# A change to a kernel

A Trainium2 kernel in raw Bass. Each change is traced through the code before it is run; then its result is given, and at the end why.

## The inputs

The reference program's inputs, by name, type and shape:

~~~text
x: float32 [1, 128, 128]
ctx_768: float32 [1, 2048, 96]
mask_BxS2_bk0: bool [1, 2048]
mask_BxS2_bf1: bool [1, 2048]
L0_xattn_Wq: float32 [128, 1024]
L0_xattn_Wk: float32 [96, 1024]
L0_xattn_Wv: float32 [96, 1024]
L0_xattn_Wo: float32 [1024, 128]
L0_xattn_bo: float32 [128]
L0_attn_Wa_w: float32 [32, 128]
L0_attn_Wa_b: float32 [32]
L0_attn_B_w: float32 [32, 128]
L0_attn_C_w: float32 [128, 32]
L0_attn_D_w: float32 [128, 128]
L0_ffn_gate_w: float32 [128, 8]
L0_ffn_gate_b: float32 [8]
L0_ffn_w1: float32 [8, 128, 512]
L0_ffn_b1: float32 [8, 512]
L0_ffn_w2: float32 [8, 512, 128]
L0_ffn_b2: float32 [8, 128]
L1_xattn_Wq: float32 [128, 128]
L1_xattn_bq: float32 [128]
L1_xattn_Wk: float32 [96, 128]
L1_xattn_bk: float32 [128]
L1_xattn_Wv: float32 [96, 128]
L1_xattn_bv: float32 [128]
L1_xattn_Wo: float32 [128, 128]
L1_xattn_bo: float32 [128]
L1_attn_in_proj_w: float32 [512, 128]
L1_attn_conv_w: float32 [256, 4]
L1_attn_conv_b: float32 [256]
L1_attn_x_proj_w: float32 [33, 256]
L1_attn_A_log: float32 [256, 16]
L1_attn_D_param: float32 [256]
L1_attn_dt_w: float32 [256, 1]
L1_attn_dt_b: float32 [256]
L1_attn_out_w: float32 [128, 256]
L1_attn_ln_g: float32 [256]
L1_attn_ln_b: float32 [256]
L1_ffn_gate_w: float32 [64, 128]
L1_ffn_gate_bias: float32 [64]
L1_ffn_eg_w: float32 [64, 64, 128]
L1_ffn_eu_w: float32 [64, 64, 128]
L1_ffn_ed_w: float32 [64, 128, 64]
L1_ffn_sg_w: float32 [128, 128]
L1_ffn_su_w: float32 [128, 128]
L1_ffn_sd_w: float32 [128, 128]
L2_xattn_ln_x_g: float32 [96]
L2_xattn_ln_x_b: float32 [96]
L2_xattn_ln_l_g: float32 [128]
L2_xattn_ln_l_b: float32 [128]
L2_xattn_qn_g: float32 [64]
L2_xattn_kn_g: float32 [64]
L2_xattn_Wq: float32 [128, 128]
L2_xattn_Wkv: float32 [256, 96]
L2_xattn_Wlkv: float32 [256, 128]
L2_xattn_Wo: float32 [128, 128]
L2_xattn_bo: float32 [128]
L2_attn_Wq: float32 [128, 128]
L2_attn_bq: float32 [128]
L2_attn_Wk: float32 [128, 128]
L2_attn_bk: float32 [128]
L2_attn_Wv: float32 [128, 128]
L2_attn_bv: float32 [128]
L2_attn_Wo: float32 [128, 128]
L2_attn_bo: float32 [128]
L2_ffn_router_w: float32 [32, 128]
L2_ffn_expert_weights: float32 [32, 128, 128]
L3_xattn_Wq: float32 [128, 128]
L3_xattn_Wk: float32 [96, 128]
L3_xattn_Wv: float32 [96, 128]
L3_xattn_Wo: float32 [128, 128]
L3_attn_Wq: float32 [128, 128]
L3_attn_Wk: float32 [128, 128]
L3_attn_Wv: float32 [128, 128]
L3_ffn_kernel: bfloat16 [128, 128]
L3_ffn_input_scale: float32 [1]
L3_ffn_kernel_scale: float32 [1]
L3_ffn_bias: bfloat16 [128]
~~~

## The kernel

This version passes the check below. Parts that the changes do not touch are left out, as marked.

~~~python
from contextlib import ExitStack
import concourse.bass as bass
from concourse import mybir
F32 = mybir.dt.float32
F32R = mybir.dt.float32r
BF16 = mybir.dt.bfloat16
FP8 = mybir.dt.float8e4
U8 = mybir.dt.uint8
ALU = mybir.AluOpType
ACT = mybir.ActivationFunctionType
AX = mybir.AxisListType
T = 128
D = 128
C = 96
S = 2048
NC = S // 128
H = 16
# ... lines 18 to 21 left out
BIG = 1e30
# ... lines 23 to 48 left out
def perceiver(nc, a, out):
    ctx = ExitStack()
    with ctx:
        sems = {}
        def sem(name):
            if name not in sems:
                sems[name] = ctx.enter_context(nc.semaphore(name))
            return sems[name]
        def sb(name, shape, dt=F32):
            return ctx.enter_context(nc.sbuf_tensor(name, shape, dt))
# ... lines 59 to 64 left out
        w32 = sb("w32", [128, 8192])
        pbuf = sb("pbuf", [128, 3, 1024])
        ctxT = sb("ctxT", [128, S])
# ... lines 68 to 71 left out
        v3 = sb("v3", [128, NC, D])
        v1 = sb("v1", [128, NC, D])
        packs = {k: sb("pack_" + k, [128, lay[k][1]]) for k in ("ctx", "l0", "l1", "l2", "l3")}
        def w(key, name, rows=None):
            r, at, cols = lay[key][0][name]
            t = r32 if key == "x0" else packs[key]
            return t[0:r, at:at + cols]
# ... lines 79 to 82 left out
        ident = sb("ident", [128, 128])
        identb = sb("identb", [128, 128], BF16)
        ones = sb("ones", [128, 128])
        c96 = sb("c96", [128, C])
        c256 = sb("c256", [128, 128])
        half64 = sb("half64", [128, 128])
# ... lines 89 to 91 left out
        mh = sb("mh", [128, 2])
        eps = sb("eps", [128, 1])
# ... lines 94 to 99 left out
        nm = sb("nm", [128, H])
# ... lines 101 to 103 left out
        rec = sb("rec", [128, H])
# ... lines 105 to 108 left out
        att = sb("att", [128, 128])
# ... lines 110 to 117 left out
        sc1 = sb("sc1", [128, 1])
# ... lines 119 to 126 left out
        ps = ctx.enter_context(nc.psum_tensor("ps", [128, 4096], F32))
        def bank(i, n=1):
            return ps[:, 512 * i:512 * (i + n)]
        k_scr = nc.dram_tensor("k_scr", [2, 3, D, S], BF16, kind="Internal").ap()
# ... lines 131 to 134 left out
        def dve_then(ins):
            chain["dve"] += 1
            ins.then_inc(sem("dve_step"), 1)
            nc.vector.wait_ge(sem("dve_step"), chain["dve"])
        def act_then(ins):
            chain["act"] += 1
            ins.then_inc(sem("act_step"), 1)
            nc.scalar.wait_ge(sem("act_step"), chain["act"])
        def pool_then(ins):
            chain["pool"] += 1
# ... lines 145 to 150 stand in the diff
            V.wait_ge(sem("ln_stats"), k + 1)
            V.wait_ge(sem("ln_rstd"), k + 1)
# ... lines 153 to 159 stand in the diff
            act_then(A.activation(lnv[:, :], mv[:, 1:2], ACT.Ln, bias=eps[:, :]))
            A.activation(rstd[:, :], lnv[:, :], ACT.Exp, scale=-0.5).then_inc(sem("ln_rstd"), 1)
# ... lines 162 to 168 stand in the diff
            dve_then(V.max(top[:, :], lw[:, 0:width]))
            dve_then(V.memset(top2[:, :], SENT))
            dve_then(V.tensor_copy(top2[:, 0:k], top[:, 0:k]))
            dve_then(V.match_replace(lr[:, 0:width], top2[:, :], lw[:, 0:width], TAKEN))
            dve_then(V.tensor_tensor(dst, lr[:, 0:n], lw[:, 0:n], ALU.not_equal))
        def split_dve(src, t1, t2, part):
            dve_then(V.tensor_copy(part(0), src))
            dve_then(V.tensor_tensor(t1, src, part(0), ALU.subtract))
            dve_then(V.tensor_copy(part(1), t1))
            dve_then(V.tensor_tensor(t2, t1, part(1), ALU.subtract))
        def load(eng, dst, src, group):
            eng.dma_start(dst, src).then_inc(sem("d_" + group), 16)
        kreg = [w32, r32]
        kb = [4, 0]
        def kv_views(n):
            t = kreg[n]
            kt = t[:, 0:2048]
            res = t[:, 2048:4096]
            parts = t[:, 4096:7168].bitcast(BF16).rearrange("p (i s) -> p i s", i=3)
            return kt, res, parts
        def keys_pe(n):
            wk = w("ctx", "wk1") if n == 0 else w("l3", "wk")
# ... lines 191 to 202 stand in the diff
            if n == 0:
                A.activation(kt, bank(4, 4), ACT.Identity, bias=w("ctx", "bk1")).then_inc(sem("k_ev"), 1)
        def split_keys_pool(n):
            kt, res, parts = kv_views(n)
            G.wait_ge(sem("k_ev"), n + 1)
            pool_then(G.tensor_copy(parts[:, 0, :], kt))
            pool_then(G.tensor_tensor(res, kt, parts[:, 0, :], ALU.subtract))
            pool_then(G.tensor_copy(parts[:, 1, :], res))
            pool_then(G.tensor_tensor(kt, res, parts[:, 1, :], ALU.subtract))
            G.tensor_copy(parts[:, 2, :], kt).then_inc(sem("k_parts"), 1)
        def stack_keys_sync(n):
            _, _, parts = kv_views(n)
            sy = nc.sync
            sy.wait_ge(sem("k_parts"), n + 1)
            sy.dma_start(k_scr[n].rearrange("i p s -> p i s"), parts).then_inc(sem("d_kscr"), 16)
            sy.wait_ge(sem("d_kscr"), 16 * (n + 1))
            for r in range(9):
                src = k_scr[n, r % 3].rearrange("(h d) s -> d h s", h=H)
                if n == 1 and r == 0:
                    sy.wait_ge(sem("x2_done"), 1)
                sy.dma_start(KS[SHIFT + HD * r:SHIFT + HD * (r + 1), :, :], src).then_inc(sem("d_ks"), 16)
        def stack_queries_pe(n, j):
            PE.wait_ge(sem("q_parts"), n + 1)
            rows = slice(32 * j, 32 * j + 32)
# ... lines 227 to 265 left out
        def shift_pe(k, g):
            PE.wait_ge(sem("at_neg"), 4 * k + g + 1)
            if k == 0:
                PE.transpose(bank(4)[0:C + H, 0:128], nmx[:, :], ident[:, :]).then_inc(sem("at_negT"), 1)
# ... lines 270 to 295 left out
        def products_pe(k, b):
# ... lines 297 to 301 left out
            if k == 0:
                for hh in range(QH):
                    mm = PE.matmul(acc[:, 97 * hh:97 * hh + 97], p[:, 128 * hh:128 * hh + 128], ctx1[:, c, :],
                                   start=(c == 0 and hh == 0), stop=(c == NC - 1), skip_group_check=True)
            else:
                v = v1 if k == 1 else v3
                for t in range(4):
                    mm = PE.matmul(acc[32 * t:32 * t + 32, 0:256],
                                   v[:, c, 32 * g:32 * g + 32] if t < 2 else ones[:, 0:32],
                                   p[:, 256 * (t % 2):256 * (t % 2) + 256], start=(c == 0), stop=(c == NC - 1),
                                   tile_position=(0, 32 * t), skip_group_check=True)
            mm.then_inc(sem("at_pv"), 1)
        def core_pe(k, extra):
# ... lines 315 to 326 left out
            for b in range(NB):
                g, c = b // NC, b % NC
                if b + 1 < NB:
                    scores_pe(k, b + 1)
# ... lines 331 to 337 stand in the diff
                if g < 3 and c == 9:
                    shift_pe(k, g + 1)
# ... lines 340 to 342 left out
        def core_act(k):
            def clip_bound(g):
                A.wait_ge(sem("at_clipM"), g + 1)
                A.activation(E[:, 512 * g:512 * g + 512], bank(5), ACT.Identity, bias=nclamp[:, :])\
# ... lines 347 to 349 left out
            for b in range(NB):
                g, c = b // NC, b % NC
                p = P[b % PBUFS]
                if k == 1:
                    A.wait_ge(sem("at_clip"), b + 1)
                    A.activation(p, p, ACT.Exp).then_inc(sem("at_exp"), 1)
                    if g < 3 and c == 12:
                        clip_bound(g + 1)
                else:
# ... lines 359 to 361 left out
                    A.activation(p, bank(2 + b % 2), ACT.Exp).then_inc(sem("at_exp"), 1)
        def core_dve(k, extra):
# ... lines 364 to 390 left out
            def clip(b):
# ... lines 392 to 394 left out
                if b % NC == 0:
                    V.wait_ge(sem("at_clipE"), b // NC + 1)
# ... lines 397 to 399 left out
            def results(g):
                V.wait_ge(sem("at_pv"), NB * k + NC * (g + 1))
# ... lines 402 to 456 left out
        def narrow_dve(n):
# ... lines 458 to 470 left out
            if n == 0:
                dve_then(V.tensor_tensor(att[:, :], att[:, :], r1[:, :], ALU.mult))
                V.tensor_scalar(attT[:, :], att[:, :], w(key, "bv"), None, ALU.add).then_inc(sem("n_att"), 1)
            else:
                V.tensor_tensor(attT[:, :], att[:, :], r1[:, :], ALU.mult).then_inc(sem("n_att"), 1)
# ... lines 476 to 516 left out
        def x0_pe():
# ... lines 518 to 523 left out
            PE.wait_ge(sem("k_ev"), 1)
# ... lines 525 to 585 left out
        def rec_act():
# ... lines 587 to 590 left out
            A.wait_ge(sem("v_mm"), 1)
            A.activation(v1[:, :, :].rearrange("p c d -> p (c d)"), bank(3, 4), ACT.Copy).then_inc(sem("v_ev"), 1)
# ... lines 593 to 607 left out
        def moe0_pe():
            PE.wait_ge(sem("v_ev"), 1)
# ... lines 610 to 634 left out
            PE.transpose(bank(4)[0:8, 0:128], sel[:, 0:8], ident[:, :]).then_inc(sem("m0_selT"), 1)
# ... lines 636 to 647 left out
        def moe0_dve():
# ... lines 649 to 651 left out
            V.sem_inc(sem("m0_sel"), 1)
# ... lines 653 to 661 left out
        KR = ks_region
# ... lines 663 to 712 left out
        def mamba_act():
# ... lines 714 to 716 left out
            A.activation(negA[:, :], w("l1", "alog"), ACT.Exp).then_inc(sem("mb_act"), 1)
            A.wait_ge(sem("mb_conv"), 1)
            A.activation(t1, xc, ACT.Exp, scale=-1.0).then_inc(sem("mb_act"), 1)
            A.wait_ge(sem("mb_conv"), 2)
            act_then(A.activation(t2, t1, ACT.Exp))
            A.activation(t2, t2, ACT.Ln, bias=one[:, :]).then_inc(sem("mb_act"), 1)
            for c in range(2):
                A.wait_ge(sem("mb_conv"), 3 + c)
                A.activation(dA[:, c, :, :], dA[:, c, :, :], ACT.Exp).then_inc(sem("mb_act"), 1)
            A.wait_ge(sem("mb_mm"), 6)
            act_then(A.activation(r1[:, :], bank(1)[:, 0:128], ACT.Ln, bias=eps[:, :]))
            A.activation(r1[:, :], r1[:, :], ACT.Exp, scale=-0.5).then_inc(sem("mb_act"), 1)
        def mamba_dve():
# ... lines 730 to 742 left out
            V.sem_inc(sem("mb_conv"), 1)
# ... lines 744 to 758 left out
            V.sem_inc(sem("mb_conv"), 1)
# ... lines 760 to 762 left out
            V.sem_inc(sem("mb_dve"), 1)
# ... lines 764 to 786 left out
            V.sem_inc(sem("mb_dve"), 1)
# ... lines 788 to 801 left out
        def moe1_pe():
# ... lines 803 to 808 left out
            PE.transpose(bank(2)[:, 0:128], att[:, :], ident[:, :]).then_inc(sem("m1_combT"), 1)
# ... lines 810 to 827 left out
                mm.then_inc(sem("m1_down"), 1)
            for u in range(8):
# ... lines 830 to 837 stand in the diff
            A.activation(lr[:, 0:64], bank(6)[:, 128:192], ACT.Exp, scale=-1.0).then_inc(sem("m1_sig"), 1)
            A.wait_ge(sem("m1_up"), 1)
            A.activation(scr[:, 0:128], bank(0)[:, 0:128], ACT.Exp, scale=-1.0).then_inc(sem("m1_sig"), 1)
            for u in range(8):
                A.wait_ge(sem("m1_up"), u + 2)
                A.wait_ge(sem("m1_h"), u + 1)
# ... lines 844 to 849 stand in the diff
            dve_then(V.tensor_scalar(lr[:, 0:64], lr[:, 0:64], 1.0, None, ALU.add))
            dve_then(V.reciprocal(lr[:, 0:64], lr[:, 0:64]))
            dve_then(V.tensor_tensor(sm[:, :], lr[:, 0:64], gbias[:, :], ALU.add))
            dve_then(V.tensor_reduce(lw[:, 0:8], sm[:, :].rearrange("p (g e) -> p g e", g=8), AX.X, ALU.max))
# ... lines 854 to 860 left out
            dve_then(V.tensor_reduce(sc1[:, :], sm[:, :], AX.X, ALU.add))
            dve_then(V.tensor_scalar(sc1[:, :], sc1[:, :], 1e-8, None, ALU.add))
            dve_then(V.reciprocal(sc1[:, :], sc1[:, :]))
            V.tensor_scalar(att[:, :].rearrange("p (i e) -> p i e", i=2),
                            sm[:, :].unsqueeze(1).to_broadcast([128, 2, 64]), sc1[:, :], None, ALU.mult)\
# ... lines 866 to 870 left out
            dve_then(V.reciprocal(scr[:, 0:128], scr[:, 0:128]))
            dve_then(V.tensor_tensor(scr[:, 0:128], bank(0)[:, 0:128], scr[:, 0:128], ALU.mult))
            V.tensor_tensor(scr[:, 512:640], bank(1)[:, 0:128], scr[:, 0:128], ALU.mult).then_inc(sem("m1_h"), 1)
            V.wait_ge(sem("m1_h"), 1)
# ... lines 875 to 880 stand in the diff
                if u >= 2:
                    V.wait_ge(sem("m1_down"), u - 1)
                V.tensor_tensor(scr[:, 1024 + 512 * (u % 2):1536 + 512 * (u % 2)]
                                .rearrange("p (m t) -> p m t", m=4),
                                e.rearrange("p (m t) -> p m t", m=4),
# ... lines 886 to 891 stand in the diff
        KQ = KL + T
        kq2 = KR[:, 0:KQ]
        aux = KR[:, 2304:2304 + KQ]
        vv = KR[:, 4608:4608 + 17 * D].rearrange("p (c d) -> p c d", c=17)
# ... lines 896 to 1042 stand in the diff
        def lin_pe():
            PE.matmul(bank(0)[:, 0:128], w("l2", "aq"), xnT[:, :], start=True, stop=True)
            PE.matmul(bank(1)[:, 0:128], xnT[:, :], w("l2", "ak"), start=True, stop=False)
            PE.matmul(bank(1)[:, 0:128], ones[0:1, :], w("l2", "abk"), start=False, stop=True)\
                .then_inc(sem("li_mm"), 1)
            PE.matmul(bank(2)[:, 0:128], xnT[:, :], w("l2", "av"), start=True, stop=False)
            PE.matmul(bank(2)[:, 0:128], ones[0:1, :], w("l2", "abv"), start=False, stop=True)\
# ... lines 1050 to 1057 left out
            PE.transpose(bank(5)[:, 0:128], att[:, :], ident[:, :]).then_inc(sem("li_mm"), 1)
            PE.wait_ge(sem("li_dve"), 6)
            PE.matmul(bank(6)[:, 0:128], attT[:, :], w("l2", "ao"), start=True, stop=False)
            PE.matmul(bank(6)[:, 0:128], ones[0:1, :], w("l2", "abo"), start=False, stop=True)\
                .then_inc(sem("li_mm"), 1)
        def lin_act():
            A.wait_ge(sem("li_dve"), 1)
            A.activation(fe[:, 0:128], fe[:, 0:128], ACT.Exp).then_inc(sem("li_act"), 1)
            A.wait_ge(sem("li_dve"), 2)
            A.activation(fe[:, 128:256], fe[:, 128:256], ACT.Exp).then_inc(sem("li_act"), 1)
        def lin_dve():
            V.wait_ge(sem("li_mm"), 1)
            dve_then(V.tensor_scalar(fq[:, 128:256], bank(0)[:, 0:128], w("l2", "abq"), None, ALU.add))
# ... lines 1071 to 1085 left out
            V.tensor_scalar(kvm[:, 128:144], m8[:, :], sc1[:, :], None, ALU.mult).then_inc(sem("li_dve"), 1)
# ... lines 1087 to 1111 left out
        def moe2_dve():
            V.wait_ge(sem("m2_gate"), 1)
            V.tensor_reduce(nm[:, 0:1], bank(7)[:, 128:160], AX.X, ALU.max, negate=True).then_inc(sem("m2_s"), 1)
# ... lines 1115 to 1150 left out
        def self_act():
            A.wait_ge(sem("sa_dve"), 2)
            A.activation(s3, s3, ACT.Exp).then_inc(sem("sa_exp"), 1)
            for g in (1, 3):
                A.wait_ge(sem("sa_t"), g + 1)
                A.wait_ge(sem("sa_te"), g)
                A.activation(p3T[:, 512 * g:512 * g + 512], bank(g), ACT.Copy).then_inc(sem("sa_te"), 1)
# ... lines 1158 to 1186 left out
        def quantise(src, dst):
# ... lines 1188 to 1198 left out
            dve_then(V.tensor_tensor(r1[:, :], r1[:, :], r2[:, :], ALU.subtract))
# ... lines 1200 to 1208 left out
        def fp8_dve():
            V.wait_ge(sem("d_f"), 64)
            dve_then(V.reciprocal(sc1[:, :], skk[:, :]))
            dve_then(V.tensor_scalar(kq32[:, :], kq[:, :], sc1[:, :], None, ALU.mult))
            quantise(kq32[:, :], kq[:, :])
            dve_then(V.reciprocal(sc2[:, :], sin[:, :]))
# ... lines 1215 to 1218 left out
            V.sem_inc(sem("f_q"), 1)
            V.wait_ge(sem("f_mm"), 1)
            V.tensor_copy(fout[:, :], bank(0).bitcast(BF16)[:, 0:128]).then_inc(sem("f_q"), 1)
            V.wait_ge(sem("f_mm"), 2)
# ... lines 1223 to 1230 stand in the diff
        def _(sy):
            load(sy, x[:, :], a["x"], "x")
            load(sy, ctxT[0:C, :], a["ctxT"], "ctxT")
            load(sy, packs["ctx"][:, :], a["pack_ctx"], "ctx")
            load(sy, r32[:, 0:lay["x0"][1]], a["pack_x0"], "x0")
            load(sy, ctx1[:, :, 0:C], a["ctx"].rearrange("(c p) n -> p c n", p=128), "ctx1")
            load(sy, packs["l0"][:, :], a["pack_l0"], "l0")
            load(sy, packs["l1"][:, :], a["pack_l1"], "l1")
            load(sy, packs["l2"][:, :], a["pack_l2"], "l2")
            load(sy, packs["l3"][:, :], a["pack_l3"], "l3")
            load(sy, gbias[:, :], a["gbias"].to_broadcast([128, 64]), "gb")
            load(sy, kq[:, :], a["kernel"], "f")
            load(sy, fbias[:, :], a["fbias"].to_broadcast([128, 128]), "f")
            load(sy, sin[:, :], a["s_in"].to_broadcast([128, 1]), "f")
            load(sy, skk[:, :], a["s_k"].to_broadcast([128, 1]), "f")
            stack_keys_sync(0)
            load(sy, w32[:, 0:4096], a["w1"], "w12")
            load(sy, w32[:, 4096:8192], a["w2"], "w12")
            sy.wait_ge(sem("x0_done"), 1)
            load(sy, egT, a["eg"], "eg")
            load(sy, euT, a["eu"], "eg")
            sy.wait_ge(sem("m0_selT"), 2)
            load(sy, w32[:, 0:4096], a["ed"], "eg")
# ... lines 1254 to 1260 stand in the diff
            sy.dma_start(KS[KROWS:KROWS + 1, :, :], mrow3h).then_inc(sem("d_mask3"), 16)
            sy.wait_ge(sem("ks_ones"), 2)
            sy.dma_start(qs[KROWS:KROWS + 1, :], KS[0:1, 0, 0:H * T]).then_inc(sem("d_mask3"), 16)
            sy.wait_ge(sem("x_done"), 1)
            sy.dma_start(out, x[:, :]).then_inc(sem("d_out"), 16)
            sy.wait_ge(sem("d_out"), 16)
        @block.gpsimd
        def _(g):
            pool_then(G.memset(ident[:, :], 0.0))
            pool_then(G.affine_select(out=ident[:, :], in_=ident[:, :], compare_op=ALU.not_equal, fill=1.0,
                                      base=0, pattern=[[-1, 128]], channel_multiplier=1))
            pool_then(G.memset(identb[:, :], 0.0))
            pool_then(G.affine_select(out=identb[:, :], in_=identb[:, :], compare_op=ALU.not_equal, fill=1.0,
                                      base=0, pattern=[[-1, 128]], channel_multiplier=1))
            pool_then(G.memset(ones[:, :], 1.0))
            pool_then(G.memset(one[:, :], 1.0))
            pool_then(G.memset(eps[:, :], EPS))
            pool_then(G.memset(c96[:, :], 1.0 / C))
            pool_then(G.memset(c256[:, :], 1.0 / 256))
            pool_then(G.memset(ctx1[:, :, C:C + 1], 1.0))
            pool_then(G.memset(ctxT[C:128, :], 1.0))
            pool_then(G.memset(nmx[:, :], 0.0))
            pool_then(G.memset(nclamp[:, :], -CLAMP))
            pool_then(G.memset(npart[:, :, :], 0.0))
            pool_then(G.memset(m16[:, :], 0.0))
            for b in (0, 16, 32, 96):
                pool_then(G.affine_select(out=m16[:, :], in_=m16[:, :], compare_op=ALU.not_equal, fill=1.0,
                                          base=-b, pattern=[[-1, H]], channel_multiplier=1))
            for t, wd, n, v, inner in ((m8, HD, H, 1.0, 1), (mh, 64, 2, 1.0, 1), (half64, 64, 2, 1.0 / 64, 64)):
                pool_then(G.memset(t[:, :], v))
                view = t[:, :].rearrange("p (h i) -> p h i", h=n)
                pool_then(G.affine_select(out=view, in_=view, compare_op=ALU.is_ge, fill=0.0, base=0,
                                          pattern=[[-wd, n], [0, inner]], channel_multiplier=1))
                pool_then(G.affine_select(out=view, in_=view, compare_op=ALU.is_ge, fill=0.0, base=wd - 1,
                                          pattern=[[wd, n], [0, inner]], channel_multiplier=-1))
            G.sem_inc(sem("consts"), 1)
# ... lines 1297 to 1302 stand in the diff
            G.sem_inc(sem("ks_ones"), 1)
        @block.scalar
        def _(act):
# ... lines 1306 to 1322 left out
            x2_act()
# ... lines 1324 to 1333 left out
        def _(dve):
            V.wait_ge(sem("consts"), 1)
            dve_then(V.tensor_reduce(m4[:, :], m8[:, :].rearrange("p (g j) -> p j g", g=4), AX.X, ALU.add))
# ... lines 1337 to 1340 left out
            V.tensor_copy(ctxR[:, :], ctxT[0:C, :]).then_inc(sem("ctxR"), 1)
            x0_dve()
            V.sem_inc(sem("x0_done"), 1)
# ... lines 1344 to 1349 left out
            narrow_dve(0)
            norm_dve(4)
# ... lines 1352 to 1368 stand in the diff
            lin_dve()
            norm_dve(8)
# ... lines 1371 to 1378 left out
        def _(pe):
            PE.wait_ge(sem("consts"), 1)
            norm_pe(0)
# ... lines 1382 to 1385 left out
            norm_pe(1)
            rec_pe()
            norm_pe(2)
            moe0_pe()
            norm_pe(3)
            PE.wait_ge(sem("d_l1"), 16)
            narrow_pe(0)
# ... lines 1393 to 1406 stand in the diff
            norm_pe(8)
            moe2_pe()
            norm_pe(9)
            narrow_pe(1)
            norm_pe(10)
            self_pe()
            norm_pe(11)
# ... lines 1414 to 1495 left out
~~~

## The check

Each version is built for the chip and then run in the instruction-level simulator with its race detector on. The run must end, and the outputs must be finite and agree with the reference within bounds. A version can fail by a data race, a semaphore race, a deadlock, NaN or inf, wrong values, a read of memory that it has not written, or a refusal by the build. The simulator fills memory that was never written with NaN and refuses most reads of bytes that still belong to an earlier tile.

## Change 1, to the kernel above

~~~diff
--- before.py
+++ after.py
@@ -145,6 +145,8 @@
             ins.then_inc(sem("pool_step"), 1)
             nc.gpsimd.wait_ge(sem("pool_step"), chain["pool"])
         V, A, PE, G = nc.vector, nc.scalar, nc.tensor, nc.gpsimd
+        def turned(k):
+            return k + 1 - (k >= 6)
         def norm_dve(k):
             dve_then(V.bn_stats(st[:, :], x[:, :]))
             V.bn_aggr(mv[:, :], st[:, :]).then_inc(sem("ln_stats"), 1)
@@ -153,7 +155,9 @@
             V.tensor_scalar(xn[:, :], x[:, :], mv[:, 0:1], rstd[:, :], ALU.subtract, ALU.mult)\
                 .then_inc(sem("ln_xn"), 1)
             V.wait_ge(sem("ln_xn"), k + 1)
-            V.wait_ge(sem("ln_t"), k + 1)
+            if k == 6:
+                return
+            V.wait_ge(sem("ln_t"), turned(k))
             V.tensor_copy(xnT[:, :], bank(7)[:, 0:128]).then_inc(sem("ln_xnT"), 1)
         def norm_act(k):
             A.wait_ge(sem("ln_stats"), k + 1)
@@ -162,7 +166,7 @@
         def norm_pe(k):
             PE.wait_ge(sem("ln_xn"), k + 1)
             PE.transpose(bank(7)[:, 0:128], xn[:, :], ident[:, :]).then_inc(sem("ln_t"), 1)
-            PE.wait_ge(sem("ln_xnT"), k + 1)
+            PE.wait_ge(sem("ln_xnT"), turned(k))
         def top_k(n, k, dst):
             width = n + 8 - k
             dve_then(V.memset(lw[:, n:width], SENT))
@@ -191,12 +195,18 @@
             for j in range(4):
                 mm = PE.matmul(bank(kb[n] + j), wk, ctxT[0:C, 512 * j:512 * j + 512], start=True, stop=True)
             mm.then_inc(sem("k_mm"), 1)
-        def values_pe(n, first):
+        def values_pe(n, first, chunks=range(NC)):
             wv = w("ctx", "wv1") if n == 0 else w("l3", "wv")
-            for c in range(NC):
-                mm = PE.matmul(ps[:, 512 * first + 128 * c:512 * first + 128 * c + 128],
+            for i, c in enumerate(chunks):
+                mm = PE.matmul(ps[:, 512 * first + 128 * i:512 * first + 128 * i + 128],
                                ctxT[0:C, 128 * c:128 * c + 128], wv, start=True, stop=True)
             mm.then_inc(sem("v_mm"), 1)
+        V3_PARTS = (range(12, NC), range(0, 12))
+        def values3_act(part, first):
+            A.wait_ge(sem("v_mm"), 2 + part)
+            c = V3_PARTS[part]
+            A.activation(v3[:, c[0]:c[-1] + 1, :].rearrange("p c d -> p (c d)"),
+                         ps[:, 512 * first:512 * first + 128 * len(c)], ACT.Copy).then_inc(sem("v_ev"), 1)
         def keys_act(n):
             kt, _, _ = kv_views(n)
             A.wait_ge(sem("k_mm"), n + 1)
@@ -331,7 +341,7 @@
                 if c == 0 and g == 0 and k == 1:
                     PE.wait_ge(sem("v_ev"), 1)
                 if c == 0 and g == 0 and k == 2:
-                    PE.wait_ge(sem("v_ev"), 2)
+                    PE.wait_ge(sem("v_ev"), 3)
                 if g < 3 and c < 8:
                     max_unit_pe(k, 8 * (g + 1) + c)
                 products_pe(k, b)
@@ -830,8 +840,10 @@
                 if u >= 2:
                     PE.wait_ge(sem("m1_h"), u)
                 up(u)
+                context_stats_pe(u)
                 if u >= 1:
                     down(u - 1)
+                context_keys_pe(u)
             down(7)
         def moe1_act():
             A.wait_ge(sem("m1_gate"), 1)
@@ -844,6 +856,7 @@
                 act_then(A.activation(scr[:, 0:512], bank(2 * (u % 2)), ACT.Exp, scale=-1.0))
                 act_then(A.activation(scr[:, 0:512], scr[:, 0:512], ACT.Ln, bias=one[:, :]))
                 A.activation(scr[:, 0:512], scr[:, 0:512], ACT.Exp, scale=-1.0).then_inc(sem("m1_sig"), 1)
+                context_act(u)
         def moe1_dve():
             V.wait_ge(sem("m1_sig"), 1)
             V.wait_ge(sem("d_gb"), 16)
@@ -875,6 +888,7 @@
             for u in range(8):
                 b = 2 * (u % 2)
                 e = scr[:, 0:512]
+                context_first_dve(u)
                 V.wait_ge(sem("m1_sig"), u + 3)
                 dve_then(V.tensor_tensor(e, bank(b), e, ALU.mult))
                 dve_then(V.tensor_tensor(e, bank(b + 1), e, ALU.mult))
@@ -886,6 +900,7 @@
                                 attT[:, :].unsqueeze(1).to_broadcast([128, 4, T]), ALU.mult)\
                     .then_inc(sem("m1_h"), 1)
                 V.wait_ge(sem("m1_h"), u + 2)
+                context_rest_dve(u)
             V.wait_ge(sem("m1_down"), 8)
             dve_then(V.tensor_tensor(x[:, :], bank(6)[:, 0:128], x[:, :], ALU.add))
         KL = S + T
@@ -896,147 +911,226 @@
         pp = KR[:, 6784:6784 + KL]
         ppT = KR[:, 8960:8960 + 17 * D].rearrange("p (c q) -> p c q", c=17)
         xcn = KR[0:C, 11136:13184]
-        mrow = KR[0:1, 13184:13184 + KL]
+        mrow = KR[0:1, 13184:13184 + KL // 2].bitcast(BF16)
+        onesb = ones[0:1, :].bitcast(BF16).rearrange("p (n i) -> p n i", i=2)[:, :, 1]
+        mask3u = KR[:, 15872:15872 + 512].bitcast(U8)
+        sums = rec
         mrow8 = KR[0:1, 15360:15360 + 512].bitcast(U8)
         l2s = pbuf[:, :, :].rearrange("p a b -> p (a b)")
         lnT, qm = l2s[:, 0:128], l2s[:, 128:384].rearrange("p (h q) -> p h q", h=2)
+        CJ = 4
+        def chunk(j, n=512):
+            return slice(512 * j, 512 * j + n)
+        def context_stats_pe(u):
+            if u < CJ:
+                if u >= 3:
+                    PE.wait_ge(sem("xa_key_out"), u - 2)
+                PE.matmul(bank(4)[0:C, :], c96[0:C, :], ctxT[0:C, chunk(u)], start=True, stop=True)\
+                    .then_inc(sem("xa_mean"), 1)
+            j = u - 1
+            if 0 <= j < CJ:
+                PE.wait_ge(sem("xa_square"), j + 1)
+                if j >= 2:
+                    PE.wait_ge(sem("xa_value_out"), j - 1)
+                PE.matmul(bank(5)[0:C, :], c96[0:C, :], aux[0:C, chunk(j)], start=True, stop=True)\
+                    .then_inc(sem("xa_var"), 1)
+        def context_keys_pe(u):
+            j = u - 2
+            if 0 <= j < CJ:
+                PE.wait_ge(sem("xa_ctx"), j + 1)
+                PE.wait_ge(sem("xa_centred"), min(u + 1, CJ))
+                PE.matmul(bank(4), w("l2", "wkvT")[:, 0:128], xcn[:, chunk(j)], start=True, stop=True)\
+                    .then_inc(sem("xa_key"), 1)
+                PE.wait_ge(sem("xa_rstd"), min(u, CJ))
+                for c in range(4 * j, 4 * j + 4):
+                    mm = PE.matmul(bank(5)[:, 128 * (c % 4):128 * (c % 4) + 128], xcn[:, 128 * c:128 * c + 128],
+                                   w("l2", "wkvT")[:, 128:256], start=True, stop=True)
+                mm.then_inc(sem("xa_value"), 1)
+            j = u - 3
+            if 0 <= j < CJ:
+                PE.wait_ge(sem("xa_key_square"), j + 1)
+                if j:
+                    PE.wait_ge(sem("xa_clamped"), j)
+                PE.matmul(bank(7), half64[:, :], aux[:, chunk(j)], start=True, stop=True)\
+                    .then_inc(sem("xa_length"), 1)
+        def context_act(u):
+            if u < CJ:
+                A.wait_ge(sem("xa_centred"), u + 1)
+                A.activation(aux[0:C, chunk(u)], xcn[:, chunk(u)], ACT.Square).then_inc(sem("xa_square"), 1)
+            j = u - 1
+            if 0 <= j < CJ:
+                A.wait_ge(sem("xa_var"), j + 1)
+                act_then(A.activation(aux[0:C, chunk(j)], bank(5)[0:C, :], ACT.Ln, bias=eps[0:C, :]))
+                A.activation(aux[0:C, chunk(j)], aux[0:C, chunk(j)], ACT.Exp, scale=-0.5)\
+                    .then_inc(sem("xa_rstd"), 1)
+            j = u - 2
+            if 0 <= j < CJ:
+                A.wait_ge(sem("xa_key"), j + 1)
+                A.activation(kq2[:, chunk(j)], bank(4), ACT.Copy).then_inc(sem("xa_key_out"), 1)
+                A.wait_ge(sem("xa_key_out"), j + 1)
+                A.activation(aux[:, chunk(j)], kq2[:, chunk(j)], ACT.Square).then_inc(sem("xa_key_square"), 1)
+            j = u - 3
+            if 0 <= j < CJ:
+                A.wait_ge(sem("xa_clamped"), j + 1)
+                act_then(A.activation(aux[:, chunk(j)], aux[:, chunk(j)], ACT.Ln))
+                A.activation(aux[:, chunk(j)], aux[:, chunk(j)], ACT.Exp, scale=-0.5)\
+                    .then_inc(sem("xa_key_rstd"), 1)
+        def context_first_dve(u):
+            j = u - 4
+            if 0 <= j < CJ:
+                V.wait_ge(sem("xa_key_rstd"), j + 1)
+                V.scalar_tensor_tensor(kq2[:, chunk(j)], kq2[:, chunk(j)], w("l2", "kng"), aux[:, chunk(j)],
+                                       ALU.mult, ALU.mult)
+            if u < CJ:
+                V.wait_ge(sem("xa_mean"), u + 1)
+                V.tensor_tensor(xcn[:, chunk(u)], ctxT[0:C, chunk(u)], bank(4)[0:C, :], ALU.subtract)\
+                    .then_inc(sem("xa_centred"), 1)
+        def context_rest_dve(u):
+            j = u - 1
+            if 0 <= j < CJ:
+                V.wait_ge(sem("xa_rstd"), j + 1)
+                dve_then(V.scalar_tensor_tensor(xcn[:, chunk(j)], xcn[:, chunk(j)], w("l2", "lxg"),
+                                                aux[0:C, chunk(j)], ALU.mult, ALU.mult))
+                V.tensor_scalar(xcn[:, chunk(j)], xcn[:, chunk(j)], w("l2", "lxb"), None, ALU.add)\
+                    .then_inc(sem("xa_ctx"), 1)
+            j = u - 2
+            if 0 <= j < CJ:
+                V.wait_ge(sem("xa_value"), j + 1)
+                V.tensor_copy(vv[:, 4 * j:4 * j + 4, :].rearrange("p c d -> p (c d)"), bank(5))\
+                    .then_inc(sem("xa_value_out"), 1)
+            j = u - 3
+            if 0 <= j < CJ:
+                V.wait_ge(sem("xa_length"), j + 1)
+                V.tensor_scalar(aux[:, chunk(j)], bank(7), 1e-16, None, ALU.max).then_inc(sem("xa_clamped"), 1)
+        SJ = 5
+        def x2_scores_pe(h, j):
+            n = min(512, KL - 512 * j)
+            PE.matmul(bank(j)[:, 0:n], qm[:, h, :], kq2[:, chunk(j, n)], start=True, stop=False)
+            return PE.matmul(bank(j)[:, 0:n], onesb, mrow[:, chunk(j, n)], start=False, stop=True)
+        def x2_turn_pe(h, i):
+            PE.wait_ge(sem("x2_exp"), SJ * h + i + 1)
+            if i >= 2 or h == 1:
+                PE.wait_ge(sem("x2_te"), SJ * h + i - 1)
+            if h == 1 and i == 1:
+                PE.wait_ge(sem("x2_te"), SJ)
+            for c in range(4 * i, min(4 * i + 4, 17)):
+                mm = PE.transpose(bank(5 + i % 2)[:, 128 * (c % 4):128 * (c % 4) + 128],
+                                  pp[:, 128 * c:128 * c + 128], ident[:, :])
+            mm.then_inc(sem("x2_t"), 1)
+        def x2_products_pe(h):
+            for c in range(17):
+                if c % 4 == 0:
+                    PE.wait_ge(sem("x2_te"), SJ * h + c // 4 + 1)
+                mm = PE.matmul(bank(7)[:, 128 * h:128 * h + 128], ppT[:, c, :], vv[:, c, :],
+                               start=(c == 0), stop=(c == 16))
+            mm.then_inc(sem("x2_mm"), 1)
         def x2_pe():
-            for j in range(4):
-                mm = PE.matmul(bank(j)[0:C, :], c96[0:C, :], ctxT[0:C, 512 * j:512 * j + 512], start=True, stop=True)
-            mm.then_inc(sem("x2_mm"), 1)
-            PE.wait_ge(sem("x2_act"), 1)
-            for j in range(4):
-                mm = PE.matmul(bank(4 + j)[0:C, :], c96[0:C, :], aux[0:C, 512 * j:512 * j + 512],
-                               start=True, stop=True)
-            mm.then_inc(sem("x2_mm"), 1)
+            values_pe(1, 7, V3_PARTS[0])
+            PE.wait_ge(sem("x2_dve"), 1)
+            PE.transpose(bank(4)[:, 0:128], att[:, :], ident[:, :]).then_inc(sem("x2_mm"), 1)
             PE.wait_ge(sem("x2_dve"), 2)
-            for j in range(4):
-                mm = PE.matmul(bank(j), w("l2", "wkvT")[:, 0:128], xcn[:, 512 * j:512 * j + 512],
-                               start=True, stop=True)
-            mm.then_inc(sem("x2_mm"), 1)
-            for c in range(NC):
-                mm = PE.matmul(ps[:, 2048 + 128 * c:2176 + 128 * c], xcn[:, 128 * c:128 * c + 128],
-                               w("l2", "wkvT")[:, 128:256], start=True, stop=True)
-            mm.then_inc(sem("x2_mm"), 1)
-            PE.wait_ge(sem("x2_dve"), 4)
+            PE.matmul(bank(4)[:, 128:256], w("l2", "wlT")[:, 0:128], lnT, start=True, stop=True)
+            PE.matmul(bank(4)[:, 256:384], w("l2", "wqT"), lnT, start=True, stop=True)
+            PE.matmul(bank(4)[:, 384:512], lnT, w("l2", "wlT")[:, 128:256], start=True, stop=True)\
+                .then_inc(sem("x2_mm"), 1)
+            PE.wait_ge(sem("x2_square"), 1)
+            PE.matmul(bank(5)[:, 0:256], half64[:, :], aux[:, S:KQ], start=True, stop=True)\
+                .then_inc(sem("x2_mm"), 1)
+            PE.wait_ge(sem("k_ev"), 2)
+            PE.wait_ge(sem("x2_mask"), 1)
+            PE.wait_ge(sem("x2_dve"), 3)
+            for j in range(SJ):
+                mm = x2_scores_pe(0, j)
+            mm.then_inc(sem("x2_s"), 1)
+            PE.wait_ge(sem("v_ev"), 2)
+            values_pe(1, 5, V3_PARTS[1])
+            PE.wait_ge(sem("v_ev"), 3)
+            for j in range(SJ):
+                PE.wait_ge(sem("x2_exp"), j + 1)
+                mm = x2_scores_pe(1, j)
+                if j == SJ - 1:
+                    mm.then_inc(sem("x2_s"), 1)
+                x2_turn_pe(0, j)
+            x2_products_pe(0)
+            for j in range(SJ):
+                x2_turn_pe(1, j)
+            x2_products_pe(1)
+            PE.wait_ge(sem("x2_dve"), 5)
             PE.transpose(bank(0)[:, 0:128], att[:, :], ident[:, :]).then_inc(sem("x2_mm"), 1)
-            PE.wait_ge(sem("x2_dve"), 5)
-            PE.matmul(bank(1)[:, 0:128], w("l2", "wlT")[:, 0:128], lnT, start=True, stop=True)
-            PE.matmul(bank(1)[:, 128:256], w("l2", "wqT"), lnT, start=True, stop=True)
-            PE.matmul(bank(2)[:, 0:128], lnT, w("l2", "wlT")[:, 128:256], start=True, stop=True)\
-                .then_inc(sem("x2_mm"), 1)
-            PE.wait_ge(sem("x2_act"), 2)
             PE.wait_ge(sem("x2_dve"), 6)
-            for j in range(5):
-                n = min(512, KQ - 512 * j)
-                mm = PE.matmul(bank(j)[:, 0:n], half64[:, :], aux[:, 512 * j:512 * j + n], start=True, stop=True)
-            mm.then_inc(sem("x2_mm"), 1)
-            PE.wait_ge(sem("x2_dve"), 8)
-            for h in range(2):
-                if h == 1:
-                    PE.wait_ge(sem("x2_act"), 4)
-                for j in range(5):
-                    n = min(512, KL - 512 * j)
-                    PE.matmul(bank(j)[:, 0:n], qm[:, h, :], kq2[:, 512 * j:512 * j + n], start=True, stop=False)
-                    mm = PE.matmul(bank(j)[:, 0:n], ones[0:1, :], mrow[:, 512 * j:512 * j + n],
-                                   start=False, stop=True)
-                mm.then_inc(sem("x2_mm"), 1)
-                PE.wait_ge(sem("x2_act"), 4 + h)
-                for c in range(17):
-                    if c % 4 == 0 and c:
-                        mm.then_inc(sem("x2_t"), 1)
-                    if c % 4 == 0 and c >= 8:
-                        PE.wait_ge(sem("x2_te"), 5 * h + c // 4 - 1)
-                    if c == 0 and h == 1:
-                        PE.wait_ge(sem("x2_te"), 5)
-                    mm = PE.transpose(bank(5 + c // 4 % 2)[:, 128 * (c % 4):128 * (c % 4) + 128],
-                                      pp[:, 128 * c:128 * c + 128], ident[:, :])
-                mm.then_inc(sem("x2_t"), 1)
-                PE.wait_ge(sem("x2_te"), 5 * h + 5)
-                for c in range(17):
-                    mm = PE.matmul(bank(7)[:, 128 * h:128 * h + 128], ppT[:, c, :], vv[:, c, :],
-                                   start=(c == 0), stop=(c == 16))
-                mm.then_inc(sem("x2_mm"), 1)
-            PE.wait_ge(sem("x2_dve"), 10)
-            PE.transpose(bank(0)[:, 0:128], att[:, :], ident[:, :]).then_inc(sem("x2_mm"), 1)
-            PE.wait_ge(sem("x2_dve"), 11)
             PE.matmul(bank(1)[:, 0:128], attT[:, :], w("l2", "woT"), start=True, stop=False)
             PE.matmul(bank(1)[:, 0:128], ones[0:1, :], w("l2", "bo"), start=False, stop=True)\
                 .then_inc(sem("x2_mm"), 1)
         def x2_act():
-            A.wait_ge(sem("x2_dve"), 1)
-            A.activation(aux[0:C, 0:S], xcn, ACT.Square).then_inc(sem("x2_act"), 1)
-            A.wait_ge(sem("x2_mm"), 2)
-            act_then(A.activation(aux[0:C, 0:S], bank(4, 4)[0:C, :], ACT.Ln, bias=eps[0:C, :]))
-            A.activation(aux[0:C, 0:S], aux[0:C, 0:S], ACT.Exp, scale=-0.5).then_inc(sem("x2_r"), 1)
             A.wait_ge(sem("x2_ls"), 1)
             act_then(A.activation(lnv[:, :], mv[:, 1:2], ACT.Ln, bias=eps[:, :]))
             A.activation(rstd[:, :], lnv[:, :], ACT.Exp, scale=-0.5).then_inc(sem("x2_r"), 1)
-            A.wait_ge(sem("x2_dve"), 6)
-            A.activation(aux, kq2, ACT.Square).then_inc(sem("x2_act"), 1)
-            A.wait_ge(sem("x2_dve"), 7)
-            act_then(A.activation(aux, aux, ACT.Ln))
-            A.activation(aux, aux, ACT.Exp, scale=-0.5).then_inc(sem("x2_act"), 1)
+            values3_act(0, 7)
+            A.wait_ge(sem("x2_lat"), 1)
+            A.activation(aux[:, S:KQ], kq2[:, S:KQ], ACT.Square).then_inc(sem("x2_square"), 1)
+            A.wait_ge(sem("x2_lat"), 2)
+            act_then(A.activation(aux[:, S:KQ], aux[:, S:KQ], ACT.Ln))
+            A.activation(aux[:, S:KQ], aux[:, S:KQ], ACT.Exp, scale=-0.5).then_inc(sem("x2_r"), 1)
+            values3_act(1, 5)
             for h in range(2):
                 A.wait_ge(sem("x2_m"), h + 1)
-                if h == 1:
-                    A.wait_ge(sem("x2_t"), 5)
-                A.activation(pp, ps[:, 0:KL], ACT.Exp, bias=nm[:, h:h + 1], accum_out=rec[:, h:h + 1])\
-                    .then_inc(sem("x2_act"), 1)
+                for j in range(SJ):
+                    n = min(512, KL - 512 * j)
+                    if h == 1:
+                        A.wait_ge(sem("x2_t"), j + 1)
+                    A.activation(pp[:, chunk(j, n)], bank(j)[:, 0:n], ACT.Exp, bias=nm[:, h:h + 1],
+                                 accum_out=sums[:, SJ * h + j:SJ * h + j + 1]).then_inc(sem("x2_exp"), 1)
         def x2_dve():
-            V.wait_ge(sem("x2_mm"), 1)
-            V.tensor_tensor(xcn, ctxT[0:C, :], bank(0, 4)[0:C, :], ALU.subtract).then_inc(sem("x2_dve"), 1)
-            V.wait_ge(sem("x2_dve"), 1)
-            V.wait_ge(sem("x2_r"), 1)
-            dve_then(V.tensor_tensor(xcn, xcn, aux[0:C, 0:S], ALU.mult))
-            V.tensor_scalar(xcn, xcn, w("l2", "lxg"), w("l2", "lxb"), ALU.mult, ALU.add)\
-                .then_inc(sem("x2_dve"), 1)
             dve_then(V.bn_stats(st[:, :], xn[:, :]))
             V.bn_aggr(mv[:, :], st[:, :]).then_inc(sem("x2_ls"), 1)
-            V.wait_ge(sem("d_m8"), 16)
-            dve_then(V.tensor_copy(mrow[:, 0:S], mrow8))
-            dve_then(V.tensor_scalar(mrow[:, 0:S], mrow[:, 0:S], -1.0, BIG, ALU.add, ALU.mult))
-            dve_then(V.memset(mrow[:, S:KL], 0.0))
-            V.wait_ge(sem("x2_mm"), 3)
-            V.tensor_copy(kq2[:, 0:S], bank(0, 4)).then_inc(sem("x2_dve"), 1)
-            V.wait_ge(sem("x2_mm"), 4)
-            dve_then(V.tensor_copy(KR[:, 4608:4608 + S], bank(4, 4)))
-            V.wait_ge(sem("x2_r"), 2)
+            V.wait_ge(sem("x2_r"), 1)
             V.wait_ge(sem("x2_ls"), 1)
             V.tensor_scalar(att[:, :], xn[:, :], mv[:, 0:1], rstd[:, :], ALU.subtract, ALU.mult)\
                 .then_inc(sem("x2_dve"), 1)
-            V.wait_ge(sem("x2_mm"), 5)
-            V.tensor_scalar(lnT, bank(0)[:, 0:128], w("l2", "llg"), w("l2", "llb"), ALU.mult, ALU.add)\
+            V.wait_ge(sem("d_m3"), 16)
+            V.wait_ge(sem("k_mm"), 2)
+            V.tensor_tensor(kv_views(1)[0], bank(0, 4), mask3u, ALU.mult).then_inc(sem("k_ev"), 1)
+            V.wait_ge(sem("x2_mm"), 1)
+            V.tensor_scalar(lnT, bank(4)[:, 0:128], w("l2", "llg"), w("l2", "llb"), ALU.mult, ALU.add)\
                 .then_inc(sem("x2_dve"), 1)
-            V.wait_ge(sem("x2_mm"), 6)
-            dve_then(V.tensor_copy(vv[:, 16, :], bank(2)[:, 0:128]))
-            V.tensor_copy(kq2[:, S:KQ], bank(1)[:, 0:256]).then_inc(sem("x2_dve"), 1)
-            V.wait_ge(sem("x2_dve"), 6)
-            V.wait_ge(sem("x2_mm"), 7)
-            V.tensor_scalar(aux, ps[:, 0:KQ], 1e-16, None, ALU.max).then_inc(sem("x2_dve"), 1)
-            V.wait_ge(sem("x2_act"), 3)
-            dve_then(V.tensor_tensor(kq2, kq2, aux, ALU.mult))
-            dve_then(V.tensor_scalar(kq2[:, 0:KL], kq2[:, 0:KL], w("l2", "kng"), None, ALU.mult))
-            dve_then(V.tensor_scalar(kq2[:, KL:KQ], kq2[:, KL:KQ], w("l2", "qng"), 64 ** -0.5, ALU.mult, ALU.mult))
+            V.wait_ge(sem("x2_mm"), 2)
+            V.tensor_copy(kq2[:, S:KQ], bank(4)[:, 128:384]).then_inc(sem("x2_lat"), 1)
+            dve_then(V.tensor_copy(vv[:, 16, :], bank(4)[:, 384:512]))
+            V.wait_ge(sem("x2_mm"), 3)
+            V.tensor_scalar(aux[:, S:KQ], bank(5)[:, 0:256], 1e-16, None, ALU.max).then_inc(sem("x2_lat"), 1)
+            V.wait_ge(sem("x2_r"), 2)
+            dve_then(V.scalar_tensor_tensor(kq2[:, S:KL], kq2[:, S:KL], w("l2", "kng"), aux[:, S:KL],
+                                            ALU.mult, ALU.mult))
+            dve_then(V.scalar_tensor_tensor(kq2[:, KL:KQ], kq2[:, KL:KQ], w("l2", "qng"), aux[:, KL:KQ],
+                                            ALU.mult, ALU.mult))
             for h in range(2):
-                dve_then(V.tensor_scalar(qm[:, h, :], kq2[:, KL:KQ], mh[:, h:h + 1], None, ALU.mult))
+                dve_then(V.tensor_scalar(qm[:, h, :], kq2[:, KL:KQ], mh[:, h:h + 1], 64 ** -0.5,
+                                         ALU.mult, ALU.mult))
             V.sem_inc(sem("x2_dve"), 1)
+            V.tensor_scalar(mrow3, mask3u[0:1, :], -1.0, BIG, ALU.add, ALU.mult).then_inc(sem("mrow3"), 1)
+            def largest(h):
+                V.wait_ge(sem("x2_s"), h + 1)
+                V.tensor_reduce(nm[:, h:h + 1], ps[:, 0:KL], AX.X, ALU.max, negate=True).then_inc(sem("x2_m"), 1)
+            largest(0)
             for h in range(2):
-                V.wait_ge(sem("x2_mm"), 8 + 2 * h)
-                V.tensor_reduce(nm[:, h:h + 1], ps[:, 0:KL], AX.X, ALU.max, negate=True).then_inc(sem("x2_m"), 1)
-                for i in range(5):
-                    V.wait_ge(sem("x2_t"), 5 * h + i + 1)
+                for i in range(SJ):
+                    V.wait_ge(sem("x2_t"), SJ * h + i + 1)
+                    if h == 1 and i == 0:
+                        V.wait_ge(sem("x2_mm"), 4)
                     n = min(4, 17 - 4 * i)
                     V.tensor_copy(ppT[:, 4 * i:4 * i + n, :].rearrange("p c q -> p (c q)"),
                                   bank(5 + i % 2)[:, 0:128 * n]).then_inc(sem("x2_te"), 1)
-                V.wait_ge(sem("x2_mm"), 9 + 2 * h)
-                V.wait_ge(sem("x2_act"), 4 + h)
-                dve_then(V.reciprocal(sc1[:, :], rec[:, h:h + 1]))
+                if h == 0:
+                    largest(1)
+                V.wait_ge(sem("x2_mm"), 4 + h)
+                V.wait_ge(sem("x2_exp"), SJ * h + SJ)
+                dve_then(V.tensor_reduce(sc1[:, :], sums[:, SJ * h:SJ * h + SJ], AX.X, ALU.add))
+                dve_then(V.reciprocal(sc1[:, :], sc1[:, :]))
                 V.tensor_scalar(att[:, 64 * h:64 * h + 64], bank(7)[:, 192 * h:192 * h + 64], sc1[:, :], None,
                                 ALU.mult).then_inc(sem("x2_dve"), 1)
-            V.wait_ge(sem("x2_mm"), 12)
+            V.wait_ge(sem("x2_mm"), 6)
             V.tensor_copy(attT[:, :], bank(0)[:, 0:128]).then_inc(sem("x2_dve"), 1)
-            V.wait_ge(sem("x2_mm"), 13)
+            V.wait_ge(sem("x2_mm"), 7)
             dve_then(V.tensor_tensor(x[:, :], bank(1)[:, 0:128], x[:, :], ALU.add))
         fk, fq, ve, fe = (l2s[:, 512 + 256 * i:768 + 256 * i] for i in range(4))
         kvm = l2s[:, 1536:1536 + 144]
@@ -1223,8 +1317,6 @@
             dve_then(V.tensor_scalar(fb[:, :], bank(1)[:, 0:128], skk[:, :], None, ALU.mult))
             dve_then(V.tensor_tensor(fy[:, :], fb[:, :], fbias[:, :], ALU.add))
             V.tensor_tensor(x[:, :], x[:, :], fy[:, :], ALU.add).then_inc(sem("x_done"), 1)
-        mask3 = w32[:, 0:2048]
-        mask3u = w32[:, 2048:2560].bitcast(U8)
         mrow3 = w32[0:1, 2560:3584].bitcast(BF16)
         mrow3h = mrow3.unsqueeze(1).to_broadcast([1, H, S])
         @block.sync
@@ -1254,7 +1346,6 @@
             load(sy, ew, a["ew"], "ew")
             sy.wait_ge(sem("mamba_done"), 1)
             load(sy, mrow8, a["mask2"], "m8")
-            sy.wait_ge(sem("moe1_done"), 1)
             load(sy, mask3u, a["mask3"].to_broadcast([128, S]), "m3")
             stack_keys_sync(1)
             sy.wait_ge(sem("mrow3"), 1)
@@ -1297,6 +1388,10 @@
             pool_then(G.memset(ks_region[0:SHIFT, :], TWO_ONES))
             G.sem_inc(sem("ks_ones"), 1)
             split_keys_pool(0)
+            G.wait_ge(sem("d_m8"), 16)
+            pool_then(G.memset(mrow[:, S:KL], 0.0))
+            pool_then(G.tensor_scalar(mrow[:, 0:S], mrow8, -1.0, BIG, ALU.add, ALU.mult))
+            G.sem_inc(sem("x2_mask"), 1)
             split_keys_pool(1)
             G.wait_ge(sem("x2_done"), 1)
             pool_then(G.memset(ks_region[0:SHIFT, :], TWO_ONES))
@@ -1352,17 +1447,10 @@
             mamba_dve()
             V.sem_inc(sem("mamba_done"), 1)
             norm_dve(5)
+            V.wait_ge(sem("d_l2"), 16)
             moe1_dve()
             V.sem_inc(sem("moe1_done"), 1)
-            V.wait_ge(sem("d_m3"), 16)
-            dve_then(V.tensor_copy(mask3, mask3u))
-            V.tensor_scalar(mrow3, mask3[0:1, :], -1.0, BIG, ALU.add, ALU.mult).then_inc(sem("mrow3"), 1)
-            V.wait_ge(sem("k_mm"), 2)
-            V.tensor_tensor(kv_views(1)[0], bank(0, 4), mask3, ALU.mult).then_inc(sem("k_ev"), 1)
-            V.wait_ge(sem("v_mm"), 2)
-            V.tensor_copy(v3[:, :, :].rearrange("p c d -> p (c d)"), bank(4, 4)).then_inc(sem("v_ev"), 1)
             norm_dve(6)
-            V.wait_ge(sem("d_l2"), 16)
             x2_dve()
             V.sem_inc(sem("x2_done"), 1)
             norm_dve(7)
@@ -1393,14 +1481,11 @@
             norm_pe(4)
             mamba_pe()
             norm_pe(5)
+            PE.wait_ge(sem("d_l2"), 16)
             moe1_pe()
             PE.wait_ge(sem("d_l3"), 16)
             PE.wait_ge(sem("moe1_done"), 1)
             keys_pe(1)
-            values_pe(1, 4)
-            PE.wait_ge(sem("v_ev"), 2)
-            norm_pe(6)
-            PE.wait_ge(sem("d_l2"), 16)
             x2_pe()
             norm_pe(7)
             lin_pe()
~~~

### Trace

1. Hunks in order.
 - norms: `turned(k)` skips norm 6's transpose; semaphores `ln_t`, `ln_xnT`.
 - `values_pe` gains `chunks`; `values3_act` copies `v3` in two parts; `v_mm`, `v_ev`.
 - core: `v_ev` 2 becomes 3.
 - moe1 PE, ACT and DVE loops: calls to `context_*` (banks 4, 5, 7; `xcn`, `aux`, `kq2`, `vv`; `xa_*`).
 - `mrow` becomes bf16, `onesb` is added, `mask3u` moves to KR 15872:16384, `sums = rec`.
 - x2 PE, ACT and DVE rewritten; semaphores `x2_*`.
 - sync: `moe1_done` wait removed before `mask3u`.
 - Pool builds `mrow`, then `x2_mask`.
 - DVE and PE main order: `d_l2` earlier, `norm_pe(6)` and `values_pe(1, 4)` gone.

2. Norm counts. `turned(5)` = 6, and `turned(7)` = 7. Norm 6 still raises `ln_xn` to 7 and returns before `ln_t`; `norm_pe(7)` waits `ln_xn` 8 and gives the seventh `ln_t`, which DVE awaits as 7. `turned(11)` = 11 on both sides. The counts close.

3. Values for `v3`. The first part is chunks 12..15, 4*128 = 512 columns in bank 7, raising `v_mm` to 2. The second is chunks 0..11, 1536 columns, banks 5-7, `v_mm` 3. ACT waits `2 + part`. PE waits `v_ev` 2 before the second part overwrites bank 7, and `v_ev` 3 before the first `x2_turn_pe` writes bank 5. Bank 5 also held the length sum. DVE reads it before raising `x2_lat` 2, and ACT awaits that before the rstd. Is PE ordered behind that read? PE awaits `x2_dve` 3, which DVE raises after it. Closed.

4. The moe1 loop on bank 4, by hand. Writers of the means: `PE.matmul(bank(4)[0:C, :], c96[0:C, :], ctxT[0:C, chunk(u)]...)` for u = 0..3, guarded only by `if u >= 3: PE.wait_ge(sem("xa_key_out"), u - 2)`. Reader of the means: DVE's `V.tensor_tensor(xcn[:, chunk(u)], ctxT[0:C, chunk(u)], bank(4)[0:C, :], ALU.subtract)`, which raises `xa_centred` to u + 1.
 - u = 0: mean 0 raises `xa_mean` to 1; DVE reads bank 4.
 - u = 1: `up(1)` has no `m1_h` wait printed before it, and mean 1 is written with no `xa_centred` wait. Only afterwards does PE wait `xa_square` 1.
 - u = 2: PE waits `m1_h` 2, then `up(2)`, then writes mean 2.
 Question: does anything on PE before mean 2 imply that DVE finished reading mean 1?

5. Test. DVE raises `m1_h` to 1 for the shared part, and to u + 2 at the end of turn u. So `m1_h` 2 is turn 0's product. The read of mean 1 is `context_first_dve(1)`, after `m1_h` 2 in DVE order. `xa_square` 1, awaited in PE turn 1, follows `xa_centred` 1 only. `down(0)` needs turn 0's product, again `m1_h` 2. `context_keys_pe(1)` has j = -1 and waits on nothing. The first PE wait that covers the read is `xa_square` 2 or `xa_centred` 3, both after mean 2 has been issued. So mean 2's write and DVE's read of mean 1 touch bank 4, partitions 0..95, with nothing ordering them. The page "PSUM — Partial Sum Buffer" of the Trainium skill says that a TensorE write and a VectorE access to one bank and quadrant at the same time raise a collision, and that the hardware does not arbitrate. The bodies of `up` and `down` are left out, but turn 2's printed wait is on turn 0's product, the double-buffer distance of banks 0..3.

6. Bank 5, same method. The var matmul for j runs in turn j + 1, guarded by `xa_square` j + 1, and by `xa_value_out` only for j >= 2. In turn 2 var 1 waits `xa_square` 2. ACT's `context_act(1)` first issues the Square that raises `xa_square` to 2, and only then waits `xa_var` 1 and reads bank 5 with Ln for var 0. The `xa_square` 2 increment therefore comes before that read. `xa_rstd` is awaited only in `context_keys_pe(2)`, after var 1. This is a second unordered write against read, on bank 5, between PE and ACT.

7. Later turns. Turn 3: mean 3 waits `xa_key_out` 1, which follows key 0 and the read before it. Var 2 waits `xa_value_out` 1, given after value 0, itself after `xa_rstd` 2. These close. In turn 2 key 0 waits `xa_centred` 3 before reusing bank 4, which closes too. Bank 7: length j waits `xa_clamped` j.

8. Is there a cycle of waits? Turn 2: `xa_square` 2 needs `xa_centred` 2, which needs mean 1 from turn 1. `xa_ctx` 1 comes in `context_rest_dve(1)` and needs `xa_rstd` 1, from var 0 of turn 1. `xa_centred` 3 needs mean 2, already issued, and `xa_rstd` 2 needs var 1, issued before it. Turn 7: length for j = 3 waits `xa_key_square` 4 is not reached, since j = u - 3 = 4 is out of range; j = 3 runs in turn 6, whose square comes from ACT turn 5. No cycle.

9. Masks. `ones` is 1.0, bits 0x3F800000; index 1 of each bf16 pair is 0x3F80, which is 1.0. `mrow` takes 2176/2 = 1088 columns, 13184..14272, below `mrow8` at 15360, whose 512 columns end at 15872 where `mask3u` starts. Pool writes `mrow` before `x2_mask`, which PE awaits. `mrow3` stays in w32 and is written after moe1. Where `ew` lies is left out.

10. x2. `x2_mm` goes 1, 2, 3, then products 4 and 5, then 6 and 7; DVE waits match. Second-head scores in bank j wait `x2_exp` j + 1, after the reduce through `x2_m`. `sums` uses columns 0..9 of 16. `k_ev` 2 precedes the scores in banks 0-3. These close.

11. Weighing: the wait counts balance and no cycle shows. Two PSUM buffers in early moe1 turns lack an ordering: bank 4 at mean 1 and 2 against DVE's subtract, and bank 5 at var 1 against ACT's Ln. Both are missing on every schedule, and are met before any x2 value is formed. The race detector is expected to report bank 4 or bank 5 first.

Verdict before the run: it fails with a data race (chance of passing: 5 in 100).

### Result

The version failed with a data race.

~~~text
PsumBankConflict: PSUM bank conflict (core 0): DVE READ(ps) and the earlier PE WRITE(ps) both use PSUM bank 4, partitions 0-31, and nothing orders them: the earlier instruction is PE instruction #1249 and engine DVE is only synchronized with PE instructions through #1240.
Prior Instruction I-4144 :  PE Matmult out=[dt.float32@ps_set+2048:[[4096, 96], [1, 512]]] in=[dt.float32@ctxT_set+512:[[2048, 96], [1, 512]], dt.float32@c96_set:[[96, 96], [1, 96]]] start_tensor_calc=True stop_tensor_calc=True tile_size=(128, 128) tile_position=(0, 0)  update:S[xa_mean]++1
Current Instruction I-1825 : DVE TensorTensor wait:S[xa_mean]>=1 out=[dt.float32@ks_region_set+11136:[[16384, 96], [1, 512]]] in=[dt.float32@ctxT_set:[[2048, 96], [1, 512]], dt.float32@ps_set+2048:[[4096, 96], [1, 512]]] op=AluOpType.subtract  update:S[xa_centred]++1
~~~

## Trying a fix

Step 4 found it: mean 1 (PE #1249, `ctxT+512`) lacks an `xa_centred` wait, so it conflicts with DVE's mean 0 read in bank 4. Step 6 adds var 1. Key 2, key 3 (bank 4) and value 3 (bank 5) likewise lack waits on their predecessors' readers; all need them.

~~~diff
--- before.py
+++ after.py
@@ -924,4 +924,6 @@
         def context_stats_pe(u):
             if u < CJ:
+                if u:
+                    PE.wait_ge(sem("xa_centred"), u)
                 if u >= 3:
                     PE.wait_ge(sem("xa_key_out"), u - 2)
@@ -931,4 +933,6 @@
             if 0 <= j < CJ:
                 PE.wait_ge(sem("xa_square"), j + 1)
+                if j:
+                    PE.wait_ge(sem("xa_rstd"), j)
                 if j >= 2:
                     PE.wait_ge(sem("xa_value_out"), j - 1)
@@ -940,7 +944,11 @@
                 PE.wait_ge(sem("xa_ctx"), j + 1)
                 PE.wait_ge(sem("xa_centred"), min(u + 1, CJ))
+                if j:
+                    PE.wait_ge(sem("xa_key_out"), j)
                 PE.matmul(bank(4), w("l2", "wkvT")[:, 0:128], xcn[:, chunk(j)], start=True, stop=True)\
                     .then_inc(sem("xa_key"), 1)
                 PE.wait_ge(sem("xa_rstd"), min(u, CJ))
+                if j:
+                    PE.wait_ge(sem("xa_value_out"), j)
                 for c in range(4 * j, 4 * j + 4):
                     mm = PE.matmul(bank(5)[:, 128 * (c % 4):128 * (c % 4) + 128], xcn[:, 128 * c:128 * c + 128],
~~~

Each write to banks 4 and 5 in the loop now follows the read of what it replaces. Every new wait in PE turn u counts an event of DVE or ACT turn u - 1, which needs only PE work issued by turn u - 1, so no cycle appears. The remaining risk is a second fault: the left-out placement of `ew` and mamba's buffers against `mask3u`, `xcn` and `mrow`, or an ordering in the rewritten x2. A pass is more likely than not. Chance of passing: 72 in 100.

The patched version passed the check.

The run confirms that the patched version passes the check; it was not run on a chip. The patch cures the fault. Several waits, such as `xa_centred` 3 before mean 3, repeat order that other waits imply, and the chunked interleaving stays. No other place to mend shows in the printed code. The four added waits ran together, so none is proven alone. The `ew` risk rested on left-out lines.

## Why change 1 failed

The rule comes from the message and from the page "PSUM — Partial Sum Buffer" of the Trainium skill: accesses by TensorE and another engine to one bank and quadrant must be ordered.

The x2 code before the change was safe on this point: its four means had one bank each, and the keys reused banks 0-3 only after the wait on `x2_dve` 2.

A chip could be harmed: mean 0 may be overwritten before it is read, and that page says that a collision raises an error and corrupts reads.

The trace in hindsight. The verdict was right and for the right reason. Step 4 decided it by noting that mean 1 is written "with no `xa_centred` wait"; step 5 then worked through the next pair, while the message shows the pair before it. Step 6's bank 5 fault is real by the code, though no run reported it, and the patched version orders it.

Steps 4, 5 and 6 hold where they decide the case. Step 7 stopped short: it did not follow turns 4 and 5, where keys 2 and 3 lack a wait on `xa_key_out` and value 3 lacks one on `xa_value_out` 3. Step 5's remark on `down(0)` rests on left-out lines. For the simulator, the pass of the patched version, which only adds waits, bears out the claim of step 8 that there is no cycle.

To carry over. When a whole-tensor pass is cut into chunks that reuse one PSUM bank and interleaved with another loop, check for every turn, the second and the last included, that each write is ordered, by a wait of its own or by others that imply it, after the reads of what the bank held before.
